# Dense-stage bias add moved to a split fp16 matmul, with a clamp on the node degree before its reciprocal

A Trainium2 kernel in raw Bass, reviewed for correctness before it was run.

## The reference

~~~python
import numpy as np
import jax
import jax.numpy as jnp
def _softmax(x, axis=-1):
    return jax.nn.softmax(x, axis=axis)
def _gelu(x):
    return jax.nn.gelu(x, approximate=True)
def _silu(x):
    return jax.nn.silu(x)
def _sigmoid(x):
    return jax.nn.sigmoid(x)
def _layernorm(x, axis=-1, eps=1e-05):
    m = jnp.mean(x, axis=axis, keepdims=True)
    v = jnp.var(x, axis=axis, keepdims=True)
    return (x - m) / jnp.sqrt(v + eps)
def _scatter_add(tgt, idx, src, axis=0):
    return tgt.at[idx].add(src)
def _segment_sum(src, seg, n):
    return jax.ops.segment_sum(src, seg, n)
kernel_name = 'mk_gnn_resnorm_d2_gnn_r32_e4babc'
def setup_inputs(seed: int=0):
    np.random.seed(seed)
    _w = jnp.asarray
    def _rec_inputs():
        import jax
        import jax.numpy as jnp
        _gk = jax.random.key(seed)
        x = -0.0003713 + 1 * jax.random.normal(jax.random.fold_in(_gk, 1), (3125, 128), jnp.float32)
        _s = jax.random.randint(jax.random.fold_in(_gk, 2), (25000,), 0, 3125, jnp.int32)
        _d = jax.random.randint(jax.random.fold_in(_gk, 3), (25000,), 0, 3125, jnp.int32)
        _loop = jnp.arange(3125, dtype=jnp.int32)
        src = jnp.concatenate([_s, _d, _loop])
        dst = jnp.concatenate([_d, _s, _loop])
        _o = jnp.argsort(dst, stable=True)
        src = src[_o]
        dst = dst[_o]
        edge_type_64 = jax.random.randint(jax.random.fold_in(_gk, 12), (53125,), 0, 64, jnp.int32)
        return (x, src, dst, edge_type_64)
    x, src, dst, edge_type_64 = _rec_inputs()
    def _L0_gnn_setup():
        import jax, jax.numpy as jnp
        import numpy as np
        N_NODES = 3125
        N_EDGES = 18750
        HIDDEN = 128
        NUM_REL = 64
        key = jax.random.key(seed)
        ks = jax.random.split(key, 8)
        node_states = jax.random.normal(ks[0], (N_NODES, HIDDEN), dtype=jnp.float32)
        edge_index = jax.random.randint(ks[1], (2, N_EDGES), 0, N_NODES, dtype=jnp.int64)
        edge_type_ids = jax.random.randint(ks[2], (N_EDGES,), 0, NUM_REL, dtype=jnp.int64)
        s = 1.0 / np.sqrt(HIDDEN)
        W_self = jax.random.uniform(ks[3], (HIDDEN, HIDDEN), jnp.float32, -s, s)
        b_self = jax.random.uniform(ks[4], (HIDDEN,), jnp.float32, -s, s)
        W_msg = jax.random.uniform(ks[5], (HIDDEN, HIDDEN), jnp.float32, -s, s)
        b_msg = jax.random.uniform(ks[6], (HIDDEN,), jnp.float32, -s, s)
        rel_emb = jax.random.normal(ks[7], (NUM_REL, HIDDEN), dtype=jnp.float32)
        return {'node_states': node_states, 'edge_index': edge_index, 'edge_type_ids': edge_type_ids, 'W_self': W_self, 'b_self': b_self, 'W_msg': W_msg, 'b_msg': b_msg, 'rel_emb': rel_emb}
    _L0_gnn_all = _L0_gnn_setup()
    _L0_gnn_in = {k: v for k, v in _L0_gnn_all.items() if k in ('W_self', 'b_self', 'W_msg', 'b_msg', 'rel_emb')}
    del _L0_gnn_all
    def _L1_gnn_setup():
        import jax, jax.numpy as jnp
        import numpy as np
        N_NODES = 3125
        N_EDGES = 25000
        D = 128
        def segment_mean(vals, seg_ids, num_segments):
            summed = jax.ops.segment_sum(vals, seg_ids, num_segments=num_segments)
            deg = jax.ops.segment_sum(jnp.ones((vals.shape[0],), vals.dtype), seg_ids, num_segments=num_segments)
            return summed / jnp.maximum(deg, 1.0)[:, None]
        def sage_conv(x, src, dst, W_l, W_r, b, num_nodes):
            agg = segment_mean(x[src], dst, num_nodes)
            return agg @ W_l.T + b + x @ W_r.T
        def swish(h):
            return h * jax.nn.sigmoid(h)
        key = jax.random.key(seed)
        ks = jax.random.split(key, 8)
        s = 1.0 / np.sqrt(D)
        return {'x': jax.random.normal(ks[0], (N_NODES, D), jnp.float32), 'edge_index': jax.random.randint(ks[1], (2, N_EDGES), 0, N_NODES, jnp.int64), 'W1_l': jax.random.uniform(ks[2], (D, D), jnp.float32, -s, s), 'W1_r': jax.random.uniform(ks[3], (D, D), jnp.float32, -s, s), 'b1': jnp.zeros((D,), jnp.float32), 'W2_l': jax.random.uniform(ks[4], (D, D), jnp.float32, -s, s), 'W2_r': jax.random.uniform(ks[5], (D, D), jnp.float32, -s, s), 'b2': jnp.zeros((D,), jnp.float32)}
    _L1_gnn_all = _L1_gnn_setup()
    _L1_gnn_in = {k: v for k, v in _L1_gnn_all.items() if k in ('W1_l', 'W1_r', 'b1', 'W2_l', 'W2_r', 'b2')}
    del _L1_gnn_all
    return {'x': x, 'src': src, 'dst': dst, 'edge_type_64': edge_type_64, 'L0_gnn_W_self': _L0_gnn_in['W_self'], 'L0_gnn_b_self': _L0_gnn_in['b_self'], 'L0_gnn_W_msg': _L0_gnn_in['W_msg'], 'L0_gnn_b_msg': _L0_gnn_in['b_msg'], 'L0_gnn_rel_emb': _L0_gnn_in['rel_emb'], 'L1_gnn_W1_l': _L1_gnn_in['W1_l'], 'L1_gnn_W1_r': _L1_gnn_in['W1_r'], 'L1_gnn_b1': _L1_gnn_in['b1'], 'L1_gnn_W2_l': _L1_gnn_in['W2_l'], 'L1_gnn_W2_r': _L1_gnn_in['W2_r'], 'L1_gnn_b2': _L1_gnn_in['b2']}
def reference(x, src, dst, edge_type_64, L0_gnn_W_self, L0_gnn_b_self, L0_gnn_W_msg, L0_gnn_b_msg, L0_gnn_rel_emb, L1_gnn_W1_l, L1_gnn_W1_r, L1_gnn_b1, L1_gnn_W2_l, L1_gnn_W2_r, L1_gnn_b2):
    import jax
    import jax.numpy as jnp
    def _L0_gnn_ref(node_states, edge_index, edge_type_ids, W_self, b_self, W_msg, b_msg, rel_emb):
        import jax, jax.numpy as jnp
        import numpy as np
        N_NODES = 3125
        N_EDGES = 18750
        HIDDEN = 128
        NUM_REL = 64
        src = edge_index[0]
        dst = edge_index[1]
        n_nodes = node_states.shape[0]
        rel_ids = jnp.clip(edge_type_ids, 0, rel_emb.shape[0] - 1)
        rel_vec = rel_emb[rel_ids]
        msg = (node_states[src] + rel_vec) @ W_msg.T + b_msg
        agg = jax.ops.segment_sum(msg, dst, num_segments=n_nodes)
        deg = jax.ops.segment_sum(jnp.ones((dst.shape[0],), node_states.dtype), dst, num_segments=n_nodes)
        agg = agg / jnp.maximum(deg, 1.0)[:, None]
        return node_states @ W_self.T + b_self + agg
    def _L1_gnn_ref(x, edge_index, W1_l, W1_r, b1, W2_l, W2_r, b2):
        import jax, jax.numpy as jnp
        import numpy as np
        N_NODES = 3125
        N_EDGES = 25000
        D = 128
        def segment_mean(vals, seg_ids, num_segments):
            summed = jax.ops.segment_sum(vals, seg_ids, num_segments=num_segments)
            deg = jax.ops.segment_sum(jnp.ones((vals.shape[0],), vals.dtype), seg_ids, num_segments=num_segments)
            return summed / jnp.maximum(deg, 1.0)[:, None]
        def sage_conv(x, src, dst, W_l, W_r, b, num_nodes):
            agg = segment_mean(x[src], dst, num_nodes)
            return agg @ W_l.T + b + x @ W_r.T
        def swish(h):
            return h * jax.nn.sigmoid(h)
        src, dst = (edge_index[0], edge_index[1])
        n = x.shape[0]
        h = sage_conv(x, src, dst, W1_l, W1_r, b1, n)
        h = swish(h)
        out = sage_conv(h, src, dst, W2_l, W2_r, b2, n)
        return out
    edge_index = jnp.stack([src, dst])
    x = _layernorm(x + _L0_gnn_ref(x, edge_index, edge_type_64, L0_gnn_W_self, L0_gnn_b_self, L0_gnn_W_msg, L0_gnn_b_msg, L0_gnn_rel_emb), axis=-1)
    x = _layernorm(x + _L1_gnn_ref(x, edge_index, L1_gnn_W1_l, L1_gnn_W1_r, L1_gnn_b1, L1_gnn_W2_l, L1_gnn_W2_r, L1_gnn_b2), axis=-1)
    return x
_drawn_inputs = setup_inputs
def setup_inputs(seed=0):
    import zlib
    import numpy as np
    out = dict(_drawn_inputs(seed))
    spreads = {'L1_gnn_b1': (0.0, 0.1), 'L1_gnn_b2': (0.0, 0.1)}
    factors = {}
    for name, (base, spread) in spreads.items():
        noise = np.random.default_rng([zlib.crc32(name.encode()), seed]).standard_normal(out[name].shape)
        drawn = base * np.exp(spread * noise) if base else spread * noise
        out[name] = jnp.asarray(drawn.astype(out[name].dtype))
    for name, factor in factors.items():
        out[name] = (out[name] * factor).astype(out[name].dtype)
    return out
~~~

## The kernel before

This version passed the check below.

Parts that the change does not touch are left out, as marked.

~~~python
from contextlib import ExitStack
import numpy as np
import concourse.bass as bass
from concourse import mybir
ALU = mybir.AluOpType
ACT = mybir.ActivationFunctionType
AX = mybir.AxisListType
F32 = mybir.dt.float32
F16 = mybir.dt.float16
I32 = mybir.dt.int32
U32 = mybir.dt.uint32
DVE = mybir.EngineType.DVE
P = 128
N = 3125
D = 128
E = 53125
RELATIONS = 64
TILES = 416
FULL_TILES = E // P
GROUP = 2
GROUPS = TILES // GROUP
DEPTH = 2
WINDOW = 24
BLOCKS = (N + P - 1) // P
ROWS = BLOCKS + 1
HALF = ROWS // 2
COMBINED = BLOCKS * WINDOW
WIDTH = 3152
QUARTER = WIDTH // 4
CHUNK = 512
CHUNKS = (N + CHUNK - 1) // CHUNK
LAST = N - CHUNK * (CHUNKS - 1)
SUB = CHUNK // P
SPLIT = 2048.0
EARLY = 5
PERIOD = 34
LEAD = 40
UNROLL = 8
EARLY_GROUPS = ROWS - 2
MOST_EDGES = 2048.0
MOST_VALUE = 60000.0
PEAKS = 4 + CHUNKS
EPS = 1e-5
NO_NODE = 4096
WEIGHTS = ("w_msg", "w_self", "w1_l", "w1_r", "w2_l", "w2_r")
# ... lines 46 to 48 left out
def gnn_program(nc, x, src_t, dst_t, type_t, first_dst, rel_emb, w_msg, w_self, w1_l, w1_r,
                w2_l, w2_r, b_self, b_msg, b1, b2, x1_dram, h_dram, sum_dram, out):
    with ExitStack() as ctx:
        def sb(name, shape, dtype=F32):
            return ctx.enter_context(nc.sbuf_tensor(name, shape, dtype))
        def sem(name):
            return ctx.enter_context(nc.semaphore(name))
        A = sb("counts", [P, ROWS, WIDTH], F16)
# ... lines 57 to 62 left out
        WORK = 7232
# ... lines 64 to 70 left out
        iota_c, at = view(at, COMBINED, F16)
        iota_p, at = view(at, P, F16)
        PADDED = TILES + 2 * GROUP
        flat, at = view(at, PADDED * 4)
        edge_f = flat.rearrange("p (t k) -> p t k", k=4)
        combined_f, offset_f, type_f = (edge_f[:, 0:TILES, k] for k in (0, 2, 3))
        low_f = edge_f[:, :, 1]
        flat, at = view(at, DEPTH * GROUP)
        fetched = flat.rearrange("p (g t) -> p g t", g=DEPTH)
        base_i, at = view(at, GROUPS, I32)
        delta_i, at = view(at, GROUPS, I32)
        flat, at = view(at, DEPTH * ROWS)
        carry = flat.rearrange("p (s a b w) -> p s a b w", s=DEPTH, a=2, w=1)
        M_AT = at
        hot, at = view(at, DEPTH * GROUP * COMBINED, F16)
        M = hot.rearrange("p (g t c) -> p g t c", g=DEPTH, t=GROUP)
        hot, at = view(at, DEPTH * GROUP * P, F16)
        LOW = hot.rearrange("p (g t c) -> p g t c", g=DEPTH, t=GROUP)
        hot, at = view(at, DEPTH * GROUP * P, F16)
        TYPE = hot.rearrange("p (g t c) -> p g t c", g=DEPTH, t=GROUP)
        hot, at = view(at, DEPTH * GROUP * WINDOW, F16)
        WIN = hot.rearrange("p (g t c) -> p g t c", g=DEPTH, t=GROUP)
        early_sum, at = view(at, CHUNK)
# ... lines 94 to 105 left out
        late = late[:, 0:TILES]
        assert (TILES + GROUPS) * 2 <= DEPTH * GROUP * (COMBINED + P) // 2
        at = 0
        second, at = view(at, BLOCKS * 2 * D, F16)
        table1 = second.rearrange("p (b s d) -> p b s d", b=BLOCKS, s=2)
        residual = work[:, 0:CHUNK].rearrange("p (t d) -> p t d", t=SUB)
        flat, at = view(at, 2 * CHUNK)
        new = flat.rearrange("p (s t d) -> p s t d", s=2, t=SUB)
        own_T, at = view(at, CHUNK)
        flat, at = view(at, CHUNK)
        scaled = flat.rearrange("p (t d) -> p t d", t=SUB)
        degree, at = view(at, BLOCKS)
        rdeg, at = view(at, BLOCKS)
        flat, at = view(at, SUB * 6)
        stats = flat.rearrange("p (t k) -> p t k", t=SUB)
        flat, at = view(at, SUB * 2)
        moments = flat.rearrange("p (t k) -> p t k", t=SUB)
        std, at = view(at, SUB)
        ones_row, at = view(at, P)
        at = max(at, build_end)
        flat, at = view(at, CHUNK)
        own = flat.rearrange("p (t d) -> p t d", t=SUB)
        zeros = flat[:, 0:QUARTER // 2]
        flat, at = view(at, 2 * CHUNK)
        sum_T = flat.rearrange("p (s n) -> p s n", s=2)
        peaks, at = view(at, PEAKS)
        limits, at = view(at, PEAKS)
        over, at = view(at, PEAKS)
        any_over, at = view(at, 1)
        ones_col, at = view(at, 1)
        flag, at = view(at, 1, I32)
        spare, at = view(at, 1)
        ps = ctx.enter_context(nc.psum_tensor("ps", [P, 8, 512], F32))
        MESSAGES, DENSE, DEG, TURN = 4, 5, 6, 7
        EARLY_HI, EARLY_LO = 4, 5
        edges_in = sem("edges_in")
        x_in = [sem(f"x_in{k}") for k in range(2)]
        weights_in = sem("weights_in")
        constants = sem("constants")
        pads_zero = sem("pads_zero")
# ... lines 146 to 155 left out
        carried = sem("carried")
        zeros_ready = sem("zeros_ready")
        first_zeroed = sem("first_zeroed")
        rest_zeroed = sem("rest_zeroed")
        copied = sem("copied")
        early_done = sem("early_done")
        early_scaled = sem("early_scaled")
        early_summed = sem("early_summed")
        early_stored = sem("early_stored")
        early_free = sem("early_free")
        sum_loaded = [sem(f"sum_loaded{k}") for k in range(2)]
        waited = sem("waited")
        over_step = sem("over_step")
        any_ready = sem("any_ready")
        over_counted = sem("over_counted")
        flag_ready = sem("flag_ready")
        check_step = sem("check_step")
        deg_step = sem("deg_step")
        edges_checked = sem("edges_checked")
        agg_done = sem("agg_done")
        deg_done = sem("deg_done")
        turned = sem("turned")
        weights_ready = sem("weights_ready")
        messages_done = sem("messages_done")
        messages_scaled = sem("messages_scaled")
        z_ready = sem("z_ready")
        dense_done = sem("dense_done")
        lo_scaled = sem("lo_scaled")
        own_T_ready = sem("own_T_ready")
        sigmoid_done = sem("sigmoid_done")
        std_ready = sem("std_ready")
        hi_ready = sem("hi_ready")
        lo_ready = sem("lo_ready")
        rdeg_ready = sem("rdeg_ready")
        summed = sem("summed")
        y_ready = sem("y_ready")
        ln_step = sem("ln_step")
# ... lines 193 to 197 left out
        IN_SLOT = [(CHUNKS + 1) // 2, CHUNKS // 2]
# ... lines 199 to 208 left out
        def aggregated(layer, half, slot):
            return position(layer, half, slot) - EARLY
        def lead_and_post(eng, layer, lead, post, turn=None, finish=None):
            turn = turn or (lambda *chunk: None)
            finish = finish or (lambda *chunk: None)
            last = CHUNKS // 2
            lead(0, 0, CHUNK)
# ... lines 216 to 294 left out
        G_TURN, G_DENSE = slice(0, P), slice(P, P + D)
# ... lines 296 to 340 left out
        def general_sync(sp):
            def general():
                for to, given in ((g_src, src_t), (g_dst, dst_t), (g_type, type_t)):
                    sp.dma_start(to, given).then_inc(gs_edges, 16)
                for layer, (source, sink) in enumerate(((x, x1_dram), (x1_dram, h_dram),
                                                        (h_dram, out))):
# ... lines 347 to 452 left out
        def general_vector(dve):
            def general():
# ... lines 455 to 461 left out
                for k in range(4):
# ... lines 463 to 474 left out
                    if k == 0:
# ... lines 476 to 478 left out
                        dve.wait_ge(gs_lists, 2)
                        nc.vector.reciprocal(g_rdeg, g_rdeg).then_inc(gs_pass, 1)
                        dve.wait_ge(gs_pass, 1)
                        continue
                    nc.vector.tensor_tensor(g_mean_T, sums, g_rdeg, ALU.mult
                                            ).then_inc(gs_pass, 1)
                    def rows_of(tile, size, layer=k - 1):
# ... lines 486 to 502 left out
                        hold(dve, gs_std, (0 if layer == 0 else BLOCKS) + tile + 1)
                        nc.vector.reciprocal(g_std[0:size], g_std[0:size]
                                             ).then_inc(gs_step, 1)
                        hold(dve, gs_step, done + 4)
                        nc.vector.tensor_scalar(y, y, g_moments[0:size, 0:1], g_std[0:size],
                                                ALU.subtract, ALU.mult).then_inc(gs_row, 1)
                    node_tiles(dve, rows_of)
            if_over(dve, mybir.EngineType.DVE, general)
        def zero_first(memset, first_block, last_block):
            memset(A[:, first_block:last_block, 0:QUARTER].bitcast(U32), 0
                   ).then_inc(first_zeroed, 1)
        def build(eng, step, early_start=None, early_block=None, early_end=None,
                  after_lead=None):
            with eng.Fori(0, 2) as i:
                for at in range(0, LEAD // 2, UNROLL):
# ... lines 518 to 532 left out
                period(k, PERIOD)
            period(EARLY - 1, GROUPS - LEAD - PERIOD * (EARLY - 1))
        block = ctx.enter_context(nc.Block())
        @block.sync
        def _(sp):
            cut = HALF * P
            full = (BLOCKS - 1) * P
            sp.dma_start(stage_x[:, 0:HALF, :], x[0:cut, :].rearrange("(b p) d -> p b d", p=P)
                         ).then_inc(x_in[0], 16)
            sp.dma_start(stage_x[:, HALF:BLOCKS - 1, :],
                         x[cut:full, :].rearrange("(b p) d -> p b d", p=P)
                         ).then_inc(x_in[1], 16)
            sp.wait_ge(pads_zero, 1)
            sp.dma_start(stage_x[0:N - full, BLOCKS - 1, :], x[full:N, :]).then_inc(x_in[1], 16)
            sp.dma_start(stage_x[0:RELATIONS, BLOCKS, :], rel_emb).then_inc(x_in[1], 16)
            sp.wait_ge(constants, 1)
            for k, w in enumerate((w_msg, w_self, w1_l, w1_r, w2_l, w2_r)):
                sp.dma_start(weights[:, k, :], w).then_inc(weights_in, 16)
            for row, k, b in ((0, 0, b_self), (32, 0, b_msg), (0, 1, b1), (0, 2, b2), (0, 3, b_msg)):
                sp.dma_start(bias[row:row + 1, k, :], b).then_inc(weights_in, 16)
            for quarter in range(1, 4):
                if quarter == 1:
                    sp.wait_ge(zeros_ready, 1)
                elif quarter == 2:
                    sp.wait_ge(scalars_ready, 1)
                else:
                    sp.wait_ge(x_lo, 2)
                sp.dma_start(
                    A[:, :, quarter * QUARTER:(quarter + 1) * QUARTER].bitcast(F32),
                    zeros.unsqueeze(1).to_broadcast([P, ROWS, QUARTER // 2])
                ).then_inc(rest_zeroed, 16)
            with sp.Fori(0, EARLY) as k:
                sp.wait_ge(early_summed, k + 2)
                sp.sem_inc(waited, 1)
                sp.dma_start(sum_dram[:, bass.ds(k * CHUNK, CHUNK)], early_sum
                             ).then_inc(early_stored, 16)
                sp.wait_ge(early_stored, k * 16 + 16)
# ... lines 570 to 611 left out
        def _(pool):
            nc.gpsimd.memset(bias[:], 0.0).then_inc(constants, 1)
            nc.gpsimd.iota(iota_c, [[1, COMBINED]], base=0, channel_multiplier=0,
                           allow_small_or_imprecise_dtypes=True).then_inc(constants, 1)
# ... lines 616 to 654 left out
        def _(act):
            for to, given in ((dst_i, dst_t), (src_i, src_t), (type_i, type_t)):
                act.dma_start(to, given).then_inc(edges_in, 16)
            act.dma_start(first_i, first_dst.partition_broadcast(P)).then_inc(edges_in, 16)
            zero_first(lambda out, _: nc.scalar.memzero(out), 8, 17)
# ... lines 660 to 664 left out
            for k, half in enumerate(halves):
                act.wait_ge(x_rest, k + 1)
                nc.scalar.activation(table0[:, half, 1, :], stage_x[:, half], ACT.Copy,
                                     scale=SPLIT).then_inc(x_lo, 1)
            act.wait_ge(x_lo, 2)
            act.wait_ge(scalars_ready, 1)
            def step(first, count, _=None):
                base, delta = (nc.values_load_multi_w_load_instructions(
                    numbers[0:1, bass.ds(first, count)],
# ... lines 674 to 696 left out
            for layer in range(3):
                to_table = (table1, table0, None)[layer]
                def lead(half, slot, nodes, layer=layer):
                    q = position(layer, half, slot)
                    if layer or 2 * half + slot >= EARLY:
                        act.wait_ge(agg_done, aggregated(layer, half, slot) + 1)
                        act.wait_ge(messages_done, q - 1)
                        nc.scalar.activation(sum_T[:, slot, 0:nodes],
                                             ps[:, 2 * slot + 1, 0:nodes], ACT.Copy,
                                             scale=1.0 / SPLIT).then_inc(lo_scaled, 1)
                def turn(half, slot, nodes, layer=layer):
                    q = position(layer, half, slot)
# ... lines 709 to 726 left out
                def finish(half, slot, nodes, layer=layer, to_table=to_table):
# ... lines 728 to 740 left out
                    if layer < 2:
# ... lines 742 to 746 left out
                        nc.scalar.activation(table_rows(to_table, half, slot, nodes, 1),
                                             rows(scaled, nodes), ACT.Copy, scale=SPLIT
                                             ).then_inc(lo_ready, 1)
                lead_and_post(act, layer, lead, post, turn, finish)
            general_scalar(act)
        @block.tensor
        def _(pe):
            def count(group, slot):
# ... lines 755 to 759 left out
                for t in range(GROUP):
                    first = t == 0
                    nc.tensor.matmul(ps[:, low, 0:cut], LOW[:, slot, t], M[:, slot, t, 0:cut],
                                     start=first, stop=not first, skip_group_check=True)
                    nc.tensor.matmul(ps[:, high, 0:COMBINED - cut], LOW[:, slot, t],
                                     M[:, slot, t, cut:COMBINED],
                                     start=first, stop=not first, skip_group_check=True)
                    last = nc.tensor.matmul(ps[:, high, COMBINED - cut:cut],
                                            TYPE[:, slot, t], WIN[:, slot, t],
                                            start=False, stop=not first, skip_group_check=True)
                last.then_inc(counted, 1)
            def multiply(b, chunk_at):
                for part, bank in ((0, EARLY_HI), (1, EARLY_LO)):
                    last = nc.tensor.matmul(ps[:, bank, :], table0[:, b, part, :],
                                            A[:, b, chunk_at], start=b == 0,
                                            stop=b == ROWS - 1, skip_group_check=True)
                return last
            def early_start(k):
                pe.wait_ge(early_summed, k + 1)
                multiply(0, columns_of(k))
            def early_end(k):
                multiply(ROWS - 1, columns_of(k)).then_inc(early_done, 1)
            def columns_of(k):
                return bass.ds(k * CHUNK, CHUNK) if not isinstance(k, int) else slice(
                    k * CHUNK, (k + 1) * CHUNK)
            def step(first, count_of_groups, early_block=None):
                for j in range(count_of_groups):
                    count(first + j, j % DEPTH)
                    if early_block:
                        early_block(j)
            pe.wait_ge(x_lo, 2)
            build(pe, step, early_start, lambda k, b: multiply(b, columns_of(k)), early_end)
            pe.wait_ge(copied, GROUPS + 2)
            pe.wait_ge(early_summed, EARLY + 1)
            pe.wait_ge(constants, 8)
            pe.wait_ge(weights_in, 16 * 11)
            def aggregate(layer, half, slot, nodes):
                table = (table0, table1, table0)[layer]
                blocks = ROWS if layer == 0 else BLOCKS
                at = nodes_at(half, slot, nodes)
                for b in range(blocks):
                    if layer and isinstance(half, int) and half == slot == 0 and b % SUB == 0:
                        pe.wait_ge(lo_ready, (layer - 1) * CHUNKS + b // SUB + 1)
                    for part in range(2):
                        last = nc.tensor.matmul(ps[:, 2 * slot + part, 0:nodes],
                                                table[:, b, part, :], A[:, b, at],
                                                start=b == 0, stop=b == blocks - 1)
                last.then_inc(agg_done, 1)
            for b in range(BLOCKS):
                size = min(P, N - b * P)
                last = nc.tensor.matmul(ps[0:size, DEG, b:b + 1],
                                        A[:, BLOCKS, b * P:b * P + size], ones_h[:, 0:1],
                                        start=True, stop=True)
            last.then_inc(deg_done, 1)
            for chunk in range(EARLY, CHUNKS):
                aggregate(0, chunk // 2, chunk % 2, CHUNK if chunk < CHUNKS - 1 else LAST)
            pe.wait_ge(weights_ready, 2)
            pe.wait_ge(rdeg_ready, 1)
            for layer in range(3):
                def lead(half, slot, nodes, layer=layer):
                    q = position(layer, half, slot)
                    if layer:
                        pe.wait_ge(summed, aggregated(layer, half, slot) - 1)
                        aggregate(layer, half, slot, nodes)
                def turn(half, slot, nodes, layer=layer):
                    pe.wait_ge(own_loaded[slot], before(layer, half, slot) * 16 + 16)
                    free(pe, own_T_ready, position(layer, half, slot))
                    for t in range(1 if nodes == LAST else SUB):
                        size = min(P, nodes)
                        last = nc.tensor.transpose(ps[:, TURN, t * P:t * P + size],
                                                   own[0:size, t, :],
                                                   ident[0:size, 0:size])
                    last.then_inc(turned, 1)
                def post(half, slot, nodes, layer=layer):
                    q = position(layer, half, slot)
                    tiles = [(min(P, nodes), t, slice(t * P, t * P + min(P, nodes)))
                             for t in range(1 if nodes == LAST else SUB)]
                    if layer or 2 * half + slot >= EARLY:
                        pe.wait_ge(summed, aggregated(layer, half, slot) + 1)
                    else:
                        pe.wait_ge(sum_loaded[slot], 16 * half + 16)
                    free(pe, messages_scaled, q)
                    for size, t, at in tiles:
                        last = nc.tensor.matmul(ps[0:size, MESSAGES, t * D:(t + 1) * D],
                                                sum_T[:, slot, at], weights[:, 2 * layer, :],
                                                start=True, stop=True)
                    last.then_inc(messages_done, 1)
                    pe.wait_ge(own_T_ready, q + 1)
                    pe.wait_ge(y_ready, q + 1)
                    for size, t, at in tiles:
                        to = ps[0:size, DENSE + slot, t * D:(t + 1) * D]
                        nc.tensor.matmul(to, own_T[:, at], weights[:, (6, 3, 5)[layer], :],
                                         start=True, stop=False)
                        last = nc.tensor.matmul(to, ones_row[0:1, 0:size],
                                                bias[0:1, (3, 1, 2)[layer], :],
                                                start=False, stop=True)
                    last.then_inc(dense_done, 1)
                if layer == 2:
                    pe.wait_ge(any_ready, 1)
                    nc.tensor.matmul(ps[0:1, DEG, 0:1], any_over, ones_col,
                                     start=True, stop=True).then_inc(over_counted, 1)
                lead_and_post(pe, layer, lead, post, turn)
            general_tensor(pe)
        @block.vector
        def _(dve):
            nc.vector.memset(stage_x[:, BLOCKS - 1:ROWS, :], 0.0).then_inc(pads_zero, 1)
            nc.vector.memset(zeros, 0.0).then_inc(zeros_ready, 1)
            nc.vector.memset(carry[:], 0.0).then_inc(carried, 1)
            nc.vector.memset(edge_f[:, TILES:PADDED, :], -1.0)
            nc.vector.memset(delta_i[:, GROUPS - 1:GROUPS], 0)
            nc.vector.memset(peaks, 0.0)
            nc.vector.memset(limits[:, 0:1], (WINDOW - 1) / 2)
            nc.vector.memset(limits[:, 1:2], 0.0)
# ... lines 873 to 891 left out
            nc.vector.memset(first_i[:, 0:1], 0)
            nc.vector.tensor_scalar(low_i, src_i, P - 1, None, ALU.bitwise_and)
            nc.vector.tensor_scalar(block_i, src_i, P.bit_length() - 1, None,
                                    ALU.arith_shift_right)
            nc.vector.tensor_scalar(type_f, type_i, 0, RELATIONS - 1, ALU.max, ALU.min
                                    ).then_inc(edge_step, 1)
            dve.wait_ge(edge_step, 3)
            nc.vector.tensor_tensor(base_i, floors, first_i, ALU.max).then_inc(edge_step, 1)
            nc.vector.tensor_copy(low_f[:, 0:TILES], low_i)
            dve.wait_ge(edge_step, 4)
            nc.vector.tensor_scalar(base_i[:, 0:LEAD], base_i[:, 0:LEAD], QUARTER - WINDOW, None,
                                    ALU.min).then_inc(edge_step, 1)
            dve.wait_ge(edge_step, 5)
# ... lines 905 to 925 left out
            def one_hots(group, slot):
# ... lines 927 to 935 left out
                for t in range(GROUP):
                    nc.vector.tensor_scalar(TYPE[:, slot, t], iota_p,
                                            edge_f[:, column(tile + t), 3], None, ALU.is_equal)
                    last = nc.vector.tensor_scalar(M[:, slot, t], iota_c,
                                                   edge_f[:, column(tile + t), 0],
                                                   None, ALU.is_equal)
                last.then_inc(v_hot, 1)
            def join(group, slot):
                dve.wait_ge(counted, group + 3)
                dve.wait_ge(carried, group + 1)
                first = counts_of(slot)[:, :, :, 0:1]
                nc.vector.tensor_tensor(first, first, carry[:, slot], ALU.add
                                        ).then_inc(joined, 1)
            def step(first, count, _=None):
                for j in range(count):
                    one_hots(first + (j + 1), (j + 1) % DEPTH)
                    join(first + j, j % DEPTH)
            def early_end(k):
                dve.wait_ge(early_scaled, k + 1)
                nc.vector.tensor_tensor(early_sum, ps[:, EARLY_HI], early_sum, ALU.add
                                        ).then_inc(early_summed, 1)
            one_hots(0, 0)
# ... lines 958 to 960 left out
            middle = -(WINDOW - 1) / 2
            rest = E - FULL_TILES * P
            nc.vector.memset(off_middle[:, FULL_TILES:TILES], 0.0)
            nc.vector.memset(late[:, TILES - GROUP:TILES], 0.0).then_inc(check_step, 1)
            dve.wait_ge(check_step, 1)
            nc.vector.tensor_scalar(off_middle[:, 0:FULL_TILES], offset_f[:, 0:FULL_TILES],
                                    middle, None, ALU.add)
            nc.vector.tensor_scalar(off_middle[0:rest, FULL_TILES:TILES],
                                    offset_f[0:rest, FULL_TILES:TILES], middle, None, ALU.add)
            nc.vector.tensor_tensor(off_middle[:, TILES:TILES + GROUPS - 1],
                                    base_i[:, 1:GROUPS], base_i[:, 0:GROUPS - 1],
                                    ALU.subtract).then_inc(check_step, 1)
            dve.wait_ge(check_step, 2)
            steps = off_middle[:, TILES:TILES + GROUPS - 1]
            nc.vector.tensor_tensor(
                late[:, 0:TILES - GROUP].rearrange("p (g t) -> p g t", t=GROUP),
                offset_f[:, 0:TILES - GROUP].rearrange("p (g t) -> p g t", t=GROUP),
                steps.unsqueeze(2).to_broadcast([P, GROUPS - 1, GROUP]), ALU.subtract
            ).then_inc(check_step, 1)
            dve.wait_ge(check_step, 3)
            nc.vector.tensor_scalar(steps, steps, middle, None, ALU.add)
            nc.vector.tensor_reduce(peaks[:, 1:2], late, AX.X, ALU.max)
            nc.vector.tensor_reduce(peaks[:, 2:3], table0[:, :, 0, :], AX.XY, ALU.max,
                                    apply_absolute_value=True).then_inc(check_step, 1)
            dve.wait_ge(check_step, 4)
            nc.vector.tensor_reduce(peaks[:, 0:1], off_middle[:, 0:TILES + GROUPS - 1], AX.X,
                                    ALU.max, apply_absolute_value=True
                                    ).then_inc(edges_checked, 1)
            dve.wait_ge(edges_checked, 1)
            dve.wait_ge(copied, GROUPS + 2)
            dve.wait_ge(early_stored, 16 * EARLY)
            nc.vector.memset(table1[:, BLOCKS - 1], 0.0)
            nc.vector.memset(ones_row, 1.0).then_inc(weights_ready, 1)
            dve.wait_ge(weights_in, 16 * 11)
            nc.vector.tensor_tensor(bias[0:1, 3, :], bias[0:1, 3, :], bias[0:1, 0, :], ALU.add)
            nc.vector.tensor_tensor(weights[:, 6, :], weights[:, 1, :], ident[:], ALU.add
                                    ).then_inc(weights_ready, 1)
            nc.vector.memset(degree, MOST_EDGES / 2).then_inc(deg_step, 1)
            dve.wait_ge(deg_step, 1)
            dve.wait_ge(deg_done, 1)
            nc.vector.tensor_copy(degree[:, 0:BLOCKS - 1], ps[:, DEG, 0:BLOCKS - 1])
            nc.vector.tensor_copy(degree[0:LAST, BLOCKS - 1:BLOCKS],
                                  ps[0:LAST, DEG, BLOCKS - 1:BLOCKS]).then_inc(deg_step, 1)
            dve.wait_ge(deg_step, 2)
            nc.vector.reciprocal(rdeg, degree).then_inc(rdeg_ready, 1)
            nc.vector.tensor_scalar(degree, degree, -MOST_EDGES / 2, None, ALU.add
                                    ).then_inc(deg_step, 1)
            dve.wait_ge(deg_step, 3)
            nc.vector.tensor_reduce(peaks[:, 3:4], degree, AX.X, ALU.max,
                                    apply_absolute_value=True).then_inc(deg_step, 1)
            def peak(half, slot):
                return column(4 + half * 2 + slot)
            for layer in range(3):
                def lead(half, slot, nodes, layer=layer):
                    if layer or 2 * half + slot >= EARLY:
                        dve.wait_ge(lo_scaled, aggregated(layer, half, slot) + 1)
                        nc.vector.tensor_tensor(sum_T[:, slot, 0:nodes],
                                                ps[:, 2 * slot, 0:nodes],
                                                sum_T[:, slot, 0:nodes], ALU.add
                                                ).then_inc(summed, 1)
                def post(half, slot, nodes, layer=layer):
                    q = position(layer, half, slot)
                    size = min(P, nodes)
                    count = 1 if nodes == LAST else SUB
                    mine = new[:, slot]
                    free(dve, rows_stored[slot], before(layer, half, slot) * 16)
# ... lines 1027 to 1030 left out
                    if layer == 1:
                        nc.vector.tensor_tensor(rows(mine, nodes), products,
                                                rows(scaled, nodes), ALU.add
                                                ).then_inc(y_ready, 1)
                        dve.wait_ge(sigmoid_done, half * 2 + (slot + 1))
                        nc.vector.tensor_tensor(rows(mine, nodes), rows(mine, nodes),
                                                rows(scaled, nodes), ALU.mult
                                                ).then_inc(rows_ready, 1)
                    else:
                        if layer == 2:
                            nc.vector.tensor_tensor(rows(mine, nodes), products,
                                                    rows(scaled, nodes), ALU.add
                                                    ).then_inc(z_ready, 1)
                            dve.wait_ge(z_ready, half * 2 + (slot + 1))
                            dve.wait_ge(residual_loaded, (half * 2 + (slot + 1)) * 16)
                            nc.vector.tensor_tensor(rows(mine, nodes), rows(mine, nodes),
                                                    rows(residual, nodes), ALU.add
                                                    ).then_inc(y_ready, 1)
                        else:
                            nc.vector.tensor_tensor(rows(mine, nodes), products,
                                                    rows(scaled, nodes), ALU.add
                                                    ).then_inc(y_ready, 1)
                        dve.wait_ge(y_ready, q + 3)
# ... lines 1054 to 1063 left out
                        dve.wait_ge(std_ready, ln_chunks(layer, half, slot) + 1)
                        nc.vector.reciprocal(std[0:size, 0:count], std[0:size, 0:count]
                                             ).then_inc(ln_step, 1)
                        dve.wait_ge(ln_step, step + 3)
                        for t in range(count):
                            last = nc.vector.tensor_scalar(
                                mine[0:size, t], mine[0:size, t], moments[0:size, t, 0:1],
                                std[0:size, t:t + 1], ALU.subtract, ALU.mult)
                        last.then_inc(rows_ready, 1)
                    if layer < 2:
                        dve.wait_ge(rows_ready, q + 1)
                        if layer == 1:
                            values = mine[0:size, 0:count]
                            nc.vector.tensor_reduce(peaks[0:size, peak(half, slot)], values,
                                                    AX.XY, ALU.max, apply_absolute_value=True)
                        dve.wait_ge(hi_ready, q + 1)
                        nc.vector.tensor_tensor(
                            rows(scaled, nodes), rows(mine, nodes),
                            table_rows((table1, table0)[layer], half, slot, nodes, 0),
                            ALU.subtract).then_inc(rest_ready, 1)
                if layer == 2:
                    dve.wait_ge(rest_ready, 2 * CHUNKS)
                    dve.wait_ge(deg_step, 4)
                    nc.vector.tensor_tensor(over, peaks, limits, ALU.is_gt).then_inc(over_step, 1)
                    dve.wait_ge(over_step, 1)
                    nc.vector.tensor_reduce(any_over, over, AX.X, ALU.max).then_inc(any_ready, 1)
                    dve.wait_ge(over_counted, 1)
                    nc.vector.tensor_copy(flag[0:1, :], ps[0:1, DEG, 0:1]).then_inc(flag_ready, 1)
                lead_and_post(dve, layer, lead, post)
            general_vector(dve)
def kernel(**inputs):
    import concourse.bacc as bacc
    from concourse.bass_utils import run_bass_kernel_spmd
    arrays = {}
    def lay(name, array):
        arrays[name] = np.ascontiguousarray(array)
    def edges(a, pad):
        a = np.asarray(a)
        padded = np.full(TILES * P, pad, a.dtype)
        padded[0:E] = a
        return padded.reshape(TILES, P).T
# ... lines 1105 to 1111 left out
    for name, given in (("w_msg", "L0_gnn_W_msg"), ("w_self", "L0_gnn_W_self"),
                        ("w1_l", "L1_gnn_W1_l"), ("w1_r", "L1_gnn_W1_r"),
                        ("w2_l", "L1_gnn_W2_l"), ("w2_r", "L1_gnn_W2_r")):
        lay(name, np.asarray(inputs[given]).T)
    for name, given in (("b_self", "L0_gnn_b_self"), ("b_msg", "L0_gnn_b_msg"),
                        ("b1", "L1_gnn_b1"), ("b2", "L1_gnn_b2")):
        lay(name, np.asarray(inputs[given]).reshape(1, D))
    nc = bacc.Bacc("TRN2", target_bir_lowering=False, num_devices=1)
    args = {name: nc.dram_tensor(name, a.shape, mybir.dt.from_np(a.dtype),
                                 kind="ExternalInput").ap() for name, a in arrays.items()}
    for name, shape in (("x1_dram", (N, D)), ("h_dram", (N, D)),
                        ("sum_dram", (P, EARLY * CHUNK))):
        args[name] = nc.dram_tensor(name, shape, F32, kind="Internal").ap()
    args["out"] = nc.dram_tensor("out", (N, D), F32, kind="ExternalOutput").ap()
# ... lines 1126 to 1128 left out
~~~

## The change

The bias row of each dense stage was added by an fp32 matmul of a ones row with the bias. The change stores each bias as an fp16 high part in partition 0 and an fp16 remainder, scaled by 2048, in partition 32. One fp16 matmul against a column pattern of 1 and 1/2048 then restores the full-precision bias at fp16 matmul cost. The degree is also clamped to at least 1 before the reciprocal, so a node without edges gives a finite factor.

~~~diff
--- before.py
+++ after.py
@@ -120,9 +120,12 @@
         stats = flat.rearrange("p (t k) -> p t k", t=SUB)
         flat, at = view(at, SUB * 2)
         moments = flat.rearrange("p (t k) -> p t k", t=SUB)
         std, at = view(at, SUB)
-        ones_row, at = view(at, P)
+        flat, at = view(at, 3 * D, F16)
+        bias_h = flat[0:33].rearrange("p (k d) -> p k d", k=3)
+        flat, at = view(at, P, F16)
+        bias_scale = flat[0:33]
         at = max(at, build_end)
         flat, at = view(at, CHUNK)
         own = flat.rearrange("p (t d) -> p t d", t=SUB)
         zeros = flat[:, 0:QUARTER // 2]
@@ -170,8 +173,9 @@
         over_counted = sem("over_counted")
         flag_ready = sem("flag_ready")
         check_step = sem("check_step")
         deg_step = sem("deg_step")
+        bias_step = sem("bias_step")
         edges_checked = sem("edges_checked")
         agg_done = sem("agg_done")
         deg_done = sem("deg_done")
         turned = sem("turned")
@@ -547,9 +551,10 @@
             sp.dma_start(stage_x[0:RELATIONS, BLOCKS, :], rel_emb).then_inc(x_in[1], 16)
             sp.wait_ge(constants, 1)
             for k, w in enumerate((w_msg, w_self, w1_l, w1_r, w2_l, w2_r)):
                 sp.dma_start(weights[:, k, :], w).then_inc(weights_in, 16)
-            for row, k, b in ((0, 0, b_self), (32, 0, b_msg), (0, 1, b1), (0, 2, b2), (0, 3, b_msg)):
+            for row, k, b in ((0, 0, b_self), (32, 0, b_msg), (0, 1, b1), (0, 2, b2), (0, 3, b_msg),
+                              (32, 1, b1), (32, 2, b2), (32, 3, b_self)):
                 sp.dma_start(bias[row:row + 1, k, :], b).then_inc(weights_in, 16)
             for quarter in range(1, 4):
                 if quarter == 1:
                     sp.wait_ge(zeros_ready, 1)
@@ -791,9 +796,9 @@
             build(pe, step, early_start, lambda k, b: multiply(b, columns_of(k)), early_end)
             pe.wait_ge(copied, GROUPS + 2)
             pe.wait_ge(early_summed, EARLY + 1)
             pe.wait_ge(constants, 8)
-            pe.wait_ge(weights_in, 16 * 11)
+            pe.wait_ge(weights_in, 16 * 14)
             def aggregate(layer, half, slot, nodes):
                 table = (table0, table1, table0)[layer]
                 blocks = ROWS if layer == 0 else BLOCKS
                 at = nodes_at(half, slot, nodes)
@@ -812,9 +817,9 @@
                                         start=True, stop=True)
             last.then_inc(deg_done, 1)
             for chunk in range(EARLY, CHUNKS):
                 aggregate(0, chunk // 2, chunk % 2, CHUNK if chunk < CHUNKS - 1 else LAST)
-            pe.wait_ge(weights_ready, 2)
+            pe.wait_ge(weights_ready, 3)
             pe.wait_ge(rdeg_ready, 1)
             for layer in range(3):
                 def lead(half, slot, nodes, layer=layer):
                     q = position(layer, half, slot)
@@ -849,10 +854,10 @@
                     for size, t, at in tiles:
                         to = ps[0:size, DENSE + slot, t * D:(t + 1) * D]
                         nc.tensor.matmul(to, own_T[:, at], weights[:, (6, 3, 5)[layer], :],
                                          start=True, stop=False)
-                        last = nc.tensor.matmul(to, ones_row[0:1, 0:size],
-                                                bias[0:1, (3, 1, 2)[layer], :],
+                        last = nc.tensor.matmul(to, bias_scale[:, 0:size],
+                                                bias_h[:, (2, 0, 1)[layer], :],
                                                 start=False, stop=True)
                     last.then_inc(dense_done, 1)
                 if layer == 2:
                     pe.wait_ge(any_ready, 1)
@@ -989,24 +994,39 @@
             dve.wait_ge(edges_checked, 1)
             dve.wait_ge(copied, GROUPS + 2)
             dve.wait_ge(early_stored, 16 * EARLY)
             nc.vector.memset(table1[:, BLOCKS - 1], 0.0)
-            nc.vector.memset(ones_row, 1.0).then_inc(weights_ready, 1)
-            dve.wait_ge(weights_in, 16 * 11)
-            nc.vector.tensor_tensor(bias[0:1, 3, :], bias[0:1, 3, :], bias[0:1, 0, :], ALU.add)
+            nc.vector.memset(bias_scale, 0.0).then_inc(bias_step, 1)
+            dve.wait_ge(bias_step, 1)
+            nc.vector.memset(bias_scale[0:1], 1.0)
+            nc.vector.memset(bias_scale[32:33], 1.0 / SPLIT).then_inc(weights_ready, 1)
+            dve.wait_ge(weights_in, 16 * 14)
+            nc.vector.tensor_tensor(bias[:, 3, :], bias[:, 3, :], bias[:, 0, :], ALU.add
+                                    ).then_inc(bias_step, 1)
             nc.vector.tensor_tensor(weights[:, 6, :], weights[:, 1, :], ident[:], ALU.add
+                                    ).then_inc(weights_ready, 1)
+            dve.wait_ge(bias_step, 2)
+            nc.vector.tensor_copy(bias_h, bias[:, 1:4, :]).then_inc(bias_step, 1)
+            rest = scaled[32:33, 0:3, :]
+            dve.wait_ge(bias_step, 3)
+            nc.vector.tensor_tensor(rest, bias[32:33, 1:4, :], bias_h[32:33], ALU.subtract
+                                    ).then_inc(bias_step, 1)
+            dve.wait_ge(bias_step, 4)
+            nc.vector.tensor_scalar(bias_h[32:33], rest, SPLIT, None, ALU.mult
                                     ).then_inc(weights_ready, 1)
             nc.vector.memset(degree, MOST_EDGES / 2).then_inc(deg_step, 1)
             dve.wait_ge(deg_step, 1)
             dve.wait_ge(deg_done, 1)
             nc.vector.tensor_copy(degree[:, 0:BLOCKS - 1], ps[:, DEG, 0:BLOCKS - 1])
             nc.vector.tensor_copy(degree[0:LAST, BLOCKS - 1:BLOCKS],
                                   ps[0:LAST, DEG, BLOCKS - 1:BLOCKS]).then_inc(deg_step, 1)
             dve.wait_ge(deg_step, 2)
-            nc.vector.reciprocal(rdeg, degree).then_inc(rdeg_ready, 1)
+            nc.vector.tensor_scalar(rdeg, degree, 1.0, None, ALU.max).then_inc(deg_step, 1)
+            dve.wait_ge(deg_step, 3)
+            nc.vector.reciprocal(rdeg, rdeg).then_inc(rdeg_ready, 1)
             nc.vector.tensor_scalar(degree, degree, -MOST_EDGES / 2, None, ALU.add
                                     ).then_inc(deg_step, 1)
-            dve.wait_ge(deg_step, 3)
+            dve.wait_ge(deg_step, 4)
             nc.vector.tensor_reduce(peaks[:, 3:4], degree, AX.X, ALU.max,
                                     apply_absolute_value=True).then_inc(deg_step, 1)
             def peak(half, slot):
                 return column(4 + half * 2 + slot)
@@ -1082,9 +1102,9 @@
                             table_rows((table1, table0)[layer], half, slot, nodes, 0),
                             ALU.subtract).then_inc(rest_ready, 1)
                 if layer == 2:
                     dve.wait_ge(rest_ready, 2 * CHUNKS)
-                    dve.wait_ge(deg_step, 4)
+                    dve.wait_ge(deg_step, 5)
                     nc.vector.tensor_tensor(over, peaks, limits, ALU.is_gt).then_inc(over_step, 1)
                     dve.wait_ge(over_step, 1)
                     nc.vector.tensor_reduce(any_over, over, AX.X, ALU.max).then_inc(any_ready, 1)
                     dve.wait_ge(over_counted, 1)
~~~

## The check

The check is the build for the chip, then a run in the instruction-level simulator with its race detector on. The run must end, and the outputs must be finite and agree with the reference within bounds. The ways it can end:

A. it passes
B. a data race: two accesses to the same memory (SBUF, PSUM or DRAM) that nothing orders, a PSUM bank conflict among them
C. a semaphore race: a wait that different increments can meet, or an increment or clear that is not ordered with a wait and can change what the wait sees
D. deadlock or hang: instructions wait on each other for ever, whether the build finds the cycle, the simulator stops, or the run times out
E. NaN or inf turns up in an output or on the way
F. wrong values: finite, but they differ from the reference by more than the check allows
G. a read of memory that was never written or still holds another tile's data, or an access out of bounds
H. the build refuses the kernel: no space, an operand or instruction that the hardware rules do not allow, or a check of the builder such as low-precision accumulation
I. the chip stops the program with an error

## The review, before the run

**Space.** The second layout starts at 0. `table1` ends at word 3200, `new` at 4224, `own_T` at 4736, `scaled` at 5248 and `std` at 5334. `bias_h` takes 192 words and `bias_scale` 64, so the block ends at 5590 where `ones_row` ended at 5462. With `own`, `sum_T` and the small columns (1573 words) the end is 7163, below `WORK = 7232`. If `build_end` is above 5590, nothing after it moves. `zeros` lies in `own`, behind `at = max(at, build_end)`, so it still misses the build buffers.

**Reuse of build memory.** The new writes come after `dve.wait_ge(copied, GROUPS + 2)` and `dve.wait_ge(early_stored, 16 * EARLY)`. The vector engine's own edge checks are also over by then. These waits already stood before the writes of `degree` and `table1`. The tail of `early_sum` (4276–4788 by the visible sizes) overlaps `scaled`, and its last store has landed.

**`rest` inside `scaled`.** DVE writes and reads `scaled[32:33, 0:3, :]`, then raises `weights_ready` to 3 on the last instruction that reads it. PE waits for 3 before any message matmul. ACT first fills `scaled` from those messages, so the two uses are ordered. The earlier integer `rest` is used only above its rebinding.

**weights_in.** Six weights and eight bias rows make 14 DMAs. Both visible waits ask for `16 * 14`, the full total, so no partial count can satisfy them. SP needs only `pads_zero` and `constants` to issue them.

**bias_step.** Memset 1, add 2, copy 3, subtract 4, all on DVE. Each dependent instruction waits for its predecessor. This covers the Trainium skill's VectorE warning that the drain between two instructions does not make a same-engine read-after-write safe.

**weights_ready.** The increments are the scale memset, weight slot 6 and the scaled remainder, in DVE order. PE waits for 3.

**deg_step.** Memset 1, copy 2, clamp 3, subtract 4, reduce 5. The waits 1, 2, 3, 4 and 5 match. `rdeg_ready` still follows the PSUM reads of `DEG`, which shares bank 6 with `DENSE + 1`.

**Initialisation.** GpSimd zeroes `bias` before SP issues its DMAs, so rows 1–31 are zero. `tensor_copy(bias_h, bias[:, 1:4, :])` fills every row, and `bias_scale` is cleared whole before rows 0 and 32 are set. The copy needs `bias` to have exactly 33 partitions. Its allocation is not shown, but the existing row-32 load suits that.

**Values.** Row 32 receives `b1`, `b2` and `b_self`. The add of slot 0 (`b_self` in row 0, `b_msg` in row 32) gives `b_self + b_msg` in both rows of slot 3. Slots 1, 2, 3 become indices 0, 1, 2, so `(2, 0, 1)[layer]` is right. Row 0 keeps the rounded bias and row 32 holds the remainder times 2048. The factor 1/2048 is 2^-11, a normal fp16 number. For a bias of 0.18 the scaled remainder is below about 0.13, so nothing overflows.

**PSUM.** Each tile issues its fp32 matmul with `start=True` and then the fp16 one with `start=False`, same output and columns. By the Trainium skill's PSUM page the second accumulates where the first set the bits. A later tile's start clears bits only, after the earlier tile has finished. Both bias operands are fp16 with 33 partitions starting at 0.

**Operand rules.** The single-row vector instructions on `rest` have every operand starting at partition 32. Mixing fp32 and fp16 inputs already occurs in the `scaled` subtraction of the layers.

**Least trusted.** The omitted general path deserves the least trust. If it multiplies all 33 rows of `bias` in layers 1 and 2, row 32 is no longer zero there and the bias would be counted twice. A leftover `ones_row` there would stop the build. That path executes only when the over-limit flag is set; these inputs have self-loops and ordinary degrees, and the change does not move the limits.

Chances: A 90%, B 2%, C 1%, D 1%, E 1%, F 2%, G 1%, H 2%, I 0%.

Forecast: A

## The result

The version passed the check.

## Which parts matter

Each of these was run through the same check:

- the change without its part at lines 795 to 795 (from `pe.wait_ge(weights_in, 16 * 11)`) of the kernel before: failed with a semaphore race ("SemaphoreRace: PE (I-4261) waits for semaphore $103 weights_in >= 176, which can be met by SP (I-64) (incremented it to 112), SP (I-65) (incremented it to 128), SP (I-66) (incremented it to 144), SP (I-67) (incremented it to 160), SP (I-68) (incremented it to 176) and also by SP (I-67) (incremented it to 160), SP (I-68) (incremented it to 176), SP (I-69) (incremented it to 192), SP (I-70) (incremented it to 208), SP (I-71) (incremented it to 224): on hardware the wait may pass after either.")
- the change without its part at lines 1005 to 1086 (from `nc.vector.reciprocal(rdeg, degree).then_inc(rdeg_ready, 1)`) of the kernel before: passed the check

## Why

**The DMA count.** SP raises `weights_in` by 16 for each of six weights and eight bias rows, so the total is 14 × 16 = 224. PE and DVE both wait for `16 * 14`. Equality with the total is what makes the wait unambiguous: no smaller set of the DMAs can reach 224.

A run decides this place. With PE left at `pe.wait_ge(weights_in, 16 * 11)`, the check failed with a semaphore race: 176 can be met by different sets of the SP increments.

That failure is about the wait, not about data read early. PE still stands behind `pe.wait_ge(weights_ready, 3)`. The second and third of those increments come after DVE's own `dve.wait_ge(weights_in, 16 * 14)`. A stale 11 on the DVE side would be open to the same race (not run).

**The bias chain on DVE.** `bias_step` runs 1 (memset), 2 (slot 3 sum), 3 (fp16 copy), 4 (remainder). Each dependent instruction waits for the one before it, so neither the copy of `bias[:, 1:4, :]` nor the overwrite of `bias_h[32:33]` can overtake its predecessor. The final write of `bias_h[32:33]` carries the third `weights_ready`. Had PE kept its wait of 2, that wait would not have counted this write; its later waits, such as the one on `rdeg_ready`, which DVE raises further on, would have stood between the write and the read (not run).

**Scratch in `scaled`.** `rest` lies in partition 32 of `scaled`. Its last reader is the instruction that raises `weights_ready` to 3. PE's message matmuls come after that wait. ACT's writes of the messages to `scaled` are not printed; the name `messages_scaled` suggests that the layers fill it from those results.

**Every row of the matmul is defined.** The new matmul reads 33 rows. GpSimd clears all of `bias` and raises `constants` before SP issues the bias DMAs, so rows 1–31 are zero and the copy carries those zeros into `bias_h`. `bias_scale` is cleared whole before rows 0 and 32 are set. Setting only those two rows would have left partitions 1–31 holding whatever was in those bytes before, or never written (not run).

**Numbers.** Slots 1, 2, 3 of `bias` become indices 0, 1, 2 of `bias_h`, which `(2, 0, 1)[layer]` follows. The slot 3 sum now covers all rows, so row 32 also holds `b_self + b_msg`. That sum stays below about 0.177, its fp16 rounding error is at most 2^-14, and times 2048 this is 0.125. The factor `1.0 / SPLIT` is 2^-11, exact in fp16. Had the sum stayed on row 0, row 32 would have carried the remainder of `b_self` alone, an error of about one fp16 rounding; whether the bounds would notice is not run.

**The clamp.** `deg_step` is raised five times and the waits ask for 1 to 5 in order. The run without the clamp and its renumbered waits also passed. The inputs give every node a self-loop, so no degree is below 1, and unused entries keep `MOST_EDGES / 2`. The clamp is therefore neutral here.

**Not settled.** Nothing shows the general path executing with the new rows 32 of `bias`, nor a node without edges. No run removes the remainder row, so its share in the accuracy is unknown. No timing is shown.

## On a chip

The pass leaves open how an fp32 matmul followed by an fp16 one into the same PSUM columns behaves on silicon. The Trainium skill's PSUM page supports the accumulation by `has_written` bits, but nothing shown measures that dtype mix. Any speed gain from the fp16 operands rests on nothing shown.

## The review in hindsight

The forecast was right. The deciding step was the count "Six weights and eight bias rows make 14 DMAs", followed by the check that both visible waits ask for the full total "so no partial count can satisfy them". The run with PE's wait left at 11 failed at exactly that point, with a semaphore race.

The `bias_step`, `weights_ready` and `deg_step` counts match the code, and the review rightly tied row 32 of slot 3 to the widened add.

It placed the least trust in the general path. The pass shows that no leftover use of `ones_row` stopped the build, but it does not show that path computing a right bias, so that doubt is only partly closed. The review also did not say that the clamp does nothing for these inputs, though it mentioned the self-loops from which this follows.

## What to carry to other kernels

When DMAs that may be in flight together are added to a shared semaphore, check every wait on it against the new total. A wait below the total can then be met by different sets of DMAs, and here the check refused such a wait although a later semaphore protects the data. When a matmul is widened from one row to many, check that every row of both operands is written, and that the consumer's wait counts the last write. A guard that the inputs never exercise is not tested by a pass.
